# Rotary tables in memory of their own and loaded early, with a reworked start of the attention phase: first query sums on the Vector engine and a new order of work in the first slot

A Trainium2 kernel in raw Bass, reviewed for correctness before it was run.

## The reference

~~~python
import numpy as np
import jax
import jax.numpy as jnp
def _softmax(x, axis=-1):
    return jax.nn.softmax(x, axis=axis)
def _gelu(x):
    return jax.nn.gelu(x, approximate=True)
def _silu(x):
    return jax.nn.silu(x)
def _sigmoid(x):
    return jax.nn.sigmoid(x)
def _layernorm(x, axis=-1, eps=1e-05):
    m = jnp.mean(x, axis=axis, keepdims=True)
    v = jnp.var(x, axis=axis, keepdims=True)
    return (x - m) / jnp.sqrt(v + eps)
def _scatter_add(tgt, idx, src, axis=0):
    return tgt.at[idx].add(src)
def _segment_sum(src, seg, n):
    return jax.ops.segment_sum(src, seg, n)
kernel_name = 'mk_prb_d1_jaxref_r8_3fcf5b'
def setup_inputs(seed: int=0):
    np.random.seed(seed)
    _w = jnp.asarray
    def _L0_attn_setup():
        import math
        import jax, jax.numpy as jnp
        import numpy as np
        NUM_HEADS = 32
        NUM_KV_HEADS = 8
        HEAD_DIM = 128
        HIDDEN = 512
        ROPE_THETA = 500000.0
        ROPE_FACTOR = 8.0
        HIGH_FF = 4.0
        LOW_FF = 1.0
        ORIG_MAX_POS = 1024
        def _llama3_inv_freq():
            inv = 1.0 / ROPE_THETA ** (np.arange(0, HEAD_DIM, 2, dtype=np.float32) / HEAD_DIM)
            wavelen = 2.0 * np.pi / inv
            low_wl = ORIG_MAX_POS / LOW_FF
            high_wl = ORIG_MAX_POS / HIGH_FF
            inv_scaled = np.where(wavelen > low_wl, inv / ROPE_FACTOR, inv)
            smooth = (ORIG_MAX_POS / wavelen - LOW_FF) / (HIGH_FF - LOW_FF)
            smoothed = (1.0 - smooth) / ROPE_FACTOR * inv + smooth * inv
            is_medium = (wavelen <= low_wl) & (wavelen >= high_wl)
            return jnp.asarray(np.where(is_medium, smoothed, inv_scaled), dtype=jnp.float32)
        def _rotate_half(x):
            h = x.shape[-1] // 2
            return jnp.concatenate([-x[..., h:], x[..., :h]], axis=-1)
        key = jax.random.key(seed)
        ks = jax.random.split(key, 5)
        s = 0.02
        return {'x': jax.random.normal(ks[0], (1, 256, HIDDEN), dtype=jnp.float32), 'Wq': jax.random.normal(ks[1], (NUM_HEADS * HEAD_DIM, HIDDEN), dtype=jnp.float32) * s, 'Wk': jax.random.normal(ks[2], (NUM_KV_HEADS * HEAD_DIM, HIDDEN), dtype=jnp.float32) * s, 'Wv': jax.random.normal(ks[3], (NUM_KV_HEADS * HEAD_DIM, HIDDEN), dtype=jnp.float32) * s, 'Wo': jax.random.normal(ks[4], (HIDDEN, NUM_HEADS * HEAD_DIM), dtype=jnp.float32) * s}
    _L0_attn_in = _L0_attn_setup()
    def _L0_ffn_setup():
        import jax, jax.numpy as jnp
        import numpy as np
        DIM = 512
        INTER = 128
        E = 16
        GROUPS = 4
        LIM = 2
        K = 2
        SHARED_INTER = 2 * INTER
        SCALE = 1.0
        key = jax.random.key(seed)
        ks = jax.random.split(key, 16)
        def n(k, shape, s=0.02):
            return jax.random.normal(k, shape, jnp.float32) * s
        return {'x': jax.random.normal(ks[0], (1, 256, DIM), jnp.float32), 'router_w': n(ks[1], (DIM, E)), 'router_b': n(ks[2], (E,)), 'router_bias': n(ks[3], (E,), 1.0), 'ew1': n(ks[4], (E, DIM, INTER)), 'eb1': n(ks[5], (E, INTER)), 'ew2': n(ks[6], (E, DIM, INTER)), 'eb2': n(ks[7], (E, INTER)), 'ew3': n(ks[8], (E, INTER, DIM)), 'eb3': n(ks[9], (E, DIM)), 'sw1': n(ks[10], (DIM, SHARED_INTER)), 'sb1': n(ks[11], (SHARED_INTER,)), 'sw2': n(ks[12], (DIM, SHARED_INTER)), 'sb2': n(ks[13], (SHARED_INTER,)), 'sw3': n(ks[14], (SHARED_INTER, DIM)), 'sb3': n(ks[15], (DIM,))}
    _L0_ffn_in = _L0_ffn_setup()
    _d = {'L0_attn_x': _L0_attn_in['x'], 'L0_attn_Wq': _L0_attn_in['Wq'], 'L0_attn_Wk': _L0_attn_in['Wk'], 'L0_attn_Wv': _L0_attn_in['Wv'], 'L0_attn_Wo': _L0_attn_in['Wo'], 'L0_ffn_router_w': _L0_ffn_in['router_w'], 'L0_ffn_router_b': _L0_ffn_in['router_b'], 'L0_ffn_router_bias': _L0_ffn_in['router_bias'], 'L0_ffn_ew1': _L0_ffn_in['ew1'], 'L0_ffn_eb1': _L0_ffn_in['eb1'], 'L0_ffn_ew2': _L0_ffn_in['ew2'], 'L0_ffn_eb2': _L0_ffn_in['eb2'], 'L0_ffn_ew3': _L0_ffn_in['ew3'], 'L0_ffn_eb3': _L0_ffn_in['eb3'], 'L0_ffn_sw1': _L0_ffn_in['sw1'], 'L0_ffn_sb1': _L0_ffn_in['sb1'], 'L0_ffn_sw2': _L0_ffn_in['sw2'], 'L0_ffn_sb2': _L0_ffn_in['sb2'], 'L0_ffn_sw3': _L0_ffn_in['sw3'], 'L0_ffn_sb3': _L0_ffn_in['sb3']}
    _x0 = _d['L0_attn_x']
    _d['L0_attn_x'] = jax.random.normal(jax.random.fold_in(jax.random.key(seed), 1), (2, 512, 512), dtype=_x0.dtype)
    del _x0
    return _d
def reference(L0_attn_x, L0_attn_Wq, L0_attn_Wk, L0_attn_Wv, L0_attn_Wo, L0_ffn_router_w, L0_ffn_router_b, L0_ffn_router_bias, L0_ffn_ew1, L0_ffn_eb1, L0_ffn_ew2, L0_ffn_eb2, L0_ffn_ew3, L0_ffn_eb3, L0_ffn_sw1, L0_ffn_sb1, L0_ffn_sw2, L0_ffn_sb2, L0_ffn_sw3, L0_ffn_sb3):
    def _L0_attn_ref(x, Wq, Wk, Wv, Wo):
        import math
        import jax, jax.numpy as jnp
        import numpy as np
        NUM_HEADS = 32
        NUM_KV_HEADS = 8
        HEAD_DIM = 128
        HIDDEN = 512
        ROPE_THETA = 500000.0
        ROPE_FACTOR = 8.0
        HIGH_FF = 4.0
        LOW_FF = 1.0
        ORIG_MAX_POS = 1024
        def _llama3_inv_freq():
            inv = 1.0 / ROPE_THETA ** (np.arange(0, HEAD_DIM, 2, dtype=np.float32) / HEAD_DIM)
            wavelen = 2.0 * np.pi / inv
            low_wl = ORIG_MAX_POS / LOW_FF
            high_wl = ORIG_MAX_POS / HIGH_FF
            inv_scaled = np.where(wavelen > low_wl, inv / ROPE_FACTOR, inv)
            smooth = (ORIG_MAX_POS / wavelen - LOW_FF) / (HIGH_FF - LOW_FF)
            smoothed = (1.0 - smooth) / ROPE_FACTOR * inv + smooth * inv
            is_medium = (wavelen <= low_wl) & (wavelen >= high_wl)
            return jnp.asarray(np.where(is_medium, smoothed, inv_scaled), dtype=jnp.float32)
        def _rotate_half(x):
            h = x.shape[-1] // 2
            return jnp.concatenate([-x[..., h:], x[..., :h]], axis=-1)
        B, T, _ = x.shape
        G = NUM_HEADS // NUM_KV_HEADS
        q = jnp.einsum('bth,oh->bto', x, Wq).reshape(B, T, NUM_HEADS, HEAD_DIM).transpose(0, 2, 1, 3)
        k = jnp.einsum('bth,oh->bto', x, Wk).reshape(B, T, NUM_KV_HEADS, HEAD_DIM).transpose(0, 2, 1, 3)
        v = jnp.einsum('bth,oh->bto', x, Wv).reshape(B, T, NUM_KV_HEADS, HEAD_DIM).transpose(0, 2, 1, 3)
        inv_freq = _llama3_inv_freq()
        pos = jnp.arange(T, dtype=jnp.float32)
        freqs = pos[:, None] * inv_freq[None, :]
        emb = jnp.concatenate([freqs, freqs], axis=-1)
        cos, sin = (jnp.cos(emb), jnp.sin(emb))
        q = q * cos + _rotate_half(q) * sin
        k = k * cos + _rotate_half(k) * sin
        qg = q.reshape(B, NUM_KV_HEADS, G, T, HEAD_DIM)
        scale = 1.0 / math.sqrt(HEAD_DIM)
        scores = jnp.einsum('bkgtd,bksd->bkgts', qg, k) * scale
        causal = jnp.tril(jnp.ones((T, T), dtype=bool))
        scores = jnp.where(causal, scores, -jnp.inf)
        attn = jax.nn.softmax(scores, axis=-1)
        out = jnp.einsum('bkgts,bksd->bkgtd', attn, v)
        out = out.reshape(B, NUM_HEADS, T, HEAD_DIM).transpose(0, 2, 1, 3).reshape(B, T, NUM_HEADS * HEAD_DIM)
        return jnp.einsum('bto,ho->bth', out, Wo)
    def _L0_ffn_ref(x, router_w, router_b, router_bias, ew1, eb1, ew2, eb2, ew3, eb3, sw1, sb1, sw2, sb2, sw3, sb3):
        import jax, jax.numpy as jnp
        import numpy as np
        DIM = 512
        INTER = 128
        E = 16
        GROUPS = 4
        LIM = 2
        K = 2
        SHARED_INTER = 2 * INTER
        SCALE = 1.0
        shape = x.shape
        xt = x.reshape(-1, DIM)
        T = xt.shape[0]
        logits = xt @ router_w + router_b
        scores = jax.nn.softmax(logits.astype(jnp.float32), axis=-1) + router_bias
        g = scores.reshape(T, GROUPS, E // GROUPS)
        _, gidx = jax.lax.top_k(g.max(axis=-1), LIM)
        keep = jnp.zeros((T, GROUPS), bool).at[jnp.arange(T)[:, None], gidx].set(True)
        masked = jnp.where(keep[:, :, None], g, -jnp.inf).reshape(T, E)
        _, idx = jax.lax.top_k(masked, K)
        vals = (jnp.take_along_axis(scores, idx, axis=1) * SCALE).astype(x.dtype)
        gate = jnp.zeros((T, E), x.dtype).at[jnp.arange(T)[:, None], idx].add(vals)
        def step(y, p):
            w1, b1, w2, b2, w3, b3, ge = p
            h = jax.nn.silu(xt @ w1 + b1) * (xt @ w2 + b2)
            return (y + ge[:, None] * (h @ w3 + b3), None)
        y, _ = jax.lax.scan(step, jnp.zeros_like(xt), (ew1, eb1, ew2, eb2, ew3, eb3, gate.T))
        z = jax.nn.silu(xt @ sw1 + sb1) * (xt @ sw2 + sb2) @ sw3 + sb3
        return (y + z).reshape(shape)
    x = L0_attn_x
    xn = _layernorm(x, axis=-1)
    x = x + _L0_attn_ref(xn, L0_attn_Wq, L0_attn_Wk, L0_attn_Wv, L0_attn_Wo) + _L0_ffn_ref(xn, L0_ffn_router_w, L0_ffn_router_b, L0_ffn_router_bias, L0_ffn_ew1, L0_ffn_eb1, L0_ffn_ew2, L0_ffn_eb2, L0_ffn_ew3, L0_ffn_eb3, L0_ffn_sw1, L0_ffn_sb1, L0_ffn_sw2, L0_ffn_sb2, L0_ffn_sw3, L0_ffn_sb3)
    return x
_drawn_inputs = setup_inputs
def setup_inputs(seed=0):
    import zlib
    import numpy as np
    out = dict(_drawn_inputs(seed))
    spreads = {}
    factors = {'L0_attn_Wq': 4.271,
     'L0_attn_Wk': 4.181,
     'L0_ffn_router_w': 8.0,
     'L0_ffn_router_b': 184.084,
     'L0_ffn_eb1': 8.0,
     'L0_ffn_eb2': 8.0,
     'L0_ffn_sb1': 36.075,
     'L0_ffn_sb2': 34.934,
     'L0_ffn_sb3': 2.862}
    for name, (base, spread) in spreads.items():
        noise = np.random.default_rng([zlib.crc32(name.encode()), seed]).standard_normal(out[name].shape)
        drawn = base * np.exp(spread * noise) if base else spread * noise
        out[name] = jnp.asarray(drawn.astype(out[name].dtype))
    for name, factor in factors.items():
        out[name] = (out[name] * factor).astype(out[name].dtype)
    return out
~~~

## The kernel before

This version passed the check below.

Parts that the change does not touch are left out, as marked.

~~~python
from contextlib import ExitStack
import numpy as np
import concourse.bass as bass
from concourse import mybir
F32 = mybir.dt.float32
F32R = mybir.dt.float32r
BF16 = mybir.dt.bfloat16
ALU = mybir.AluOpType
ACT = mybir.ActivationFunctionType
AX_X = mybir.AxisListType.X
P = 128
B, T, D = 2, 512, 512
TB = T // P
NB = B * TB
HC = D // P
HEADS, KV = 32, 8
G = HEADS // KV
E, GROUPS, TOPG, TOPK = 16, 4, 2, 2
EG = E // GROUPS
SLOTS = E + 2
PAIRS = SLOTS // 2
EPS = 1e-5
BIG = 3.0e38
MASKED = -1.0e38
TR_BANKS, ROUTE_BANK, GATE_BANKS = (5, 6), 7, (4, 5)
LT_BANKS = (3, 4)
UP_BANKS, LIN_BANKS, DOWN_BANKS = (0, 1), (2, 3), (4, 5, 6, 7)
B3_BANKS = UP_BANKS + LIN_BANKS
S_BANKS, PROJ_BANK, OUT_BANK, PT_BANKS, OT_BANK = (0, 1, 2), 3, 4, (5, 6), 7
FIRST_Q_BANKS, FIRST_KV_BANKS, FIRST_KT_BANK = (0, 1, 4, 5), (2, 3), 6
SHARE = [((0, 1), (2, 3)), ((0, 1), (2, 3)), ((0,), (1,), (2,), (3,)), ((0,), (1,), (2,), (3,))]
HALVES = [((0,), (1,)), ((0,), (1,)), ((0, 1), (2, 3)), ((0, 1), (2, 3))]
USES = 12
USE0 = [0, 2, 4, 8]
TRS = 10
TR0 = [0, 1, 3, 6]
Q_SLOT, Q_ORDER = (4, 0, 1, 3), (1, 2, 5, 6)
K_SLOT, K_ORDER, V_SLOT, V_ORDER = 2, 3, 4, 4
def wait_count(eng, sem, value):
    if not isinstance(value, int) or value > 0:
        eng.wait_ge(sem, value)
def count(per_step, g, b, k):
    return (2 * per_step) * g + (per_step * b + k)
def block_before(g, b, i, n=1):
    i -= n
    return (g, b, i) if i >= 0 else (g, 0, i + TB) if b else (g - 1, 1, i + TB)
def build(nc, x, wq, wk, wv, wo, experts, eb3, router_w, router_b, router_bias,
          q_cos, q_sin, k_rot, out):
    gate_rows = nc.dram_tensor("gate_rows", (E, B * T), F32).ap()
    xt = x.rearrange("(n p) d -> n p d", p=P)
    ot = out.rearrange("(n p) d -> n p d", p=P)
    with ExitStack() as ctx:
        def sb(name, shape, dt=F32, stack=ctx):
            return stack.enter_context(nc.sbuf_tensor(name, shape, dt))
        def sem(name):
            return ctx.enter_context(nc.semaphore(name))
        y = sb("y", [P, NB, D])
        xT_hi = sb("xT_hi", [P, HC, B * T], F32R)
        xT_lo = sb("xT_lo", [P, HC, B * T], F32R)
        ident = sb("ident", [P, P])
        ident16 = sb("ident16", [P, P], BF16)
        causal = sb("causal", [P, P], BF16)
        bank = [ctx.enter_context(nc.psum_tensor(f"bank{i}", [P, 512], F32)) for i in range(8)]
        raw = sb("raw", [P, 5, D])
        wq_hi = sb("wq_hi", [P, G, D], F32R)
        wq_lo = sb("wq_lo", [P, G, D], F32R)
        wkv_hi = sb("wkv_hi", [P, HC, 2, P], F32R)
        wkv_lo = sb("wkv_lo", [P, HC, 2, P], F32R)
        early = ExitStack()
        with ExitStack() as stage1:
            xn = sb("xn", [P, NB, D], stack=stage1)
        h_hi = sb("h_hi", [P, 2, B, T], F32R, early)
        h_lo = sb("h_lo", [P, 2, B, T], F32R, early)
        stats = sb("stats", [P, NB, 6], stack=early)
        mv = sb("mv", [P, NB, 2], stack=early)
        lnt = sb("lnt", [P, 4, NB], stack=early)
        rw = sb("rw", [P, HC, E], stack=early)
        rw_hi = sb("rw_hi", [P, HC, E], F32R, early)
        rw_lo = sb("rw_lo", [P, HC, E], F32R, early)
        rb = sb("rb", [P, 2, E], stack=early)
# ... lines 81 to 84 left out
        grp = sb("grp", [P, 3, NB, GROUPS], stack=early)
        beat = sb("beat", [P, 2, NB, E, E], stack=early)
        before = sb("before", [P, E, E], stack=early)
        gates = sb("gates", [P, NB, P], stack=early)
        gT = sb("gT", [P, B * T], stack=early)
        gT_hi = sb("gT_hi", [P, B * T], F32R, early)
        gT_lo = sb("gT_lo", [P, B * T], F32R, early)
        b3 = sb("b3", [P, D], stack=early)
        b3_hi = sb("b3_hi", [P, D], F32R, early)
        b3_lo = sb("b3_lo", [P, D], F32R, early)
        eraw = sb("eraw", [P, 2, 3 * D + 2], stack=early)
        ew_hi = sb("ew_hi", [P, 2, 3, D], F32R, early)
        ew_lo = sb("ew_lo", [P, 2, 3, D], F32R, early)
        ebias = sb("ebias", [P, 2, 2], stack=early)
        gate = sb("gate", [P, 2, B * T], stack=early)
        act_out = sb("act_out", [P, 2, T], stack=early)
        hid = sb("hid", [P, 2, T], stack=early)
        early.close()
        qc = sb("qc", [P, T])
        qs = sb("qs", [P, T])
        kr = sb("kr", [P, TB, 3, 64])
        wo_hi = sb("wo_hi", [P, G, D], F32R)
        wo_lo = sb("wo_lo", [P, G, D], F32R)
        q_hi = sb("q_hi", [P, B, G, T], F32R)
        q_lo = sb("q_lo", [P, B, G, T], F32R)
        kT_hi = sb("kT_hi", [P, B, T], F32R)
        kT_lo = sb("kT_lo", [P, B, T], F32R)
        v_hi = sb("v_hi", [P, B, TB, P], F32R)
        v_lo = sb("v_lo", [P, B, TB, P], F32R)
        rot = sb("rot", [P, 3, T])
        krot = sb("krot", [P, 2, 2, P])
        ksum = sb("ksum", [P, TB, P])
        prob = sb("prob", [P, 2, G, T])
        pT_hi = sb("pT_hi", [P, 2, G * P], F32R)
        pT_lo = sb("pT_lo", [P, 2, G * P], F32R)
        oT_hi = sb("oT_hi", [P, 2, G, P], F32R)
        oT_lo = sb("oT_lo", [P, 2, G, P], F32R)
        nmax = sb("nmax", [P, TB * G])
        psum_row = sb("psum_row", [P, TB * G])
# ... lines 124 to 139 left out
        up_psum, silu_ok, lin_ok, h_ok = sem("up_psum"), sem("silu_ok"), sem("lin_ok"), sem("h_ok")
        h_hi_ok, h_split, down_psum, down_added = sem("h_hi_ok"), sem("h_split"), sem("down_psum"), sem("down_added")
        tables_in = sem("tables_in")
        raw_in = [sem(f"raw_in{s}") for s in range(5)]
        w_hi_ok, w_split, wo_hi_ok, wo_split = sem("w_hi_ok"), sem("w_split"), sem("wo_hi_ok"), sem("wo_split")
        q_psum, q_turned, q_summed, q_hi_ok, q_split = (sem(n) for n in ("q_psum", "q_turned", "q_summed", "q_hi_ok", "q_split"))
        kv_psum, k_turned, k_summed, v_hi_ok, v_split = (sem(n) for n in ("kv_psum", "k_turned", "k_summed", "v_hi_ok", "v_split"))
        kT_psum, kT_hi_ok, kT_split = sem("kT_psum"), sem("kT_hi_ok"), sem("kT_split")
# ... lines 148 to 153 left out
        EXPERTS_DONE = NB * PAIRS
        @block.sync
        def _(sp):
            def load(slot, src):
                sp.dma_start(raw[:, slot, :], src).then_inc(raw_in[slot], 16)
            for n in range(NB):
                sp.dma_start(y[:, n, :], xt[n]).then_inc(x_in[n], 16)
            sp.dma_start(rw[:, :, :], router_w.rearrange("(c p) e -> p c e", p=P)).then_inc(small_in, 16)
            sp.dma_start(rb[:, 0, :], router_b.partition_broadcast(P)).then_inc(small_in, 16)
            sp.dma_start(rb[:, 1, :], router_bias.partition_broadcast(P)).then_inc(small_in, 16)
            sp.wait_ge(b3_zero, 1)
            sp.dma_start(b3[0:E + 1, :], eb3).then_inc(small_in, 16)
            for s in range(2):
                sp.dma_start(eraw[:, s, :], experts[s]).then_inc(eraw_in[s], 16)
            sp.wait_ge(gT_copied, 1)
            sp.dma_start(gate_rows, gT[0:E, :]).then_inc(gate_stored, 16)
            sp.wait_ge(gate_stored, 16)
            for h in range(G):
                load(Q_SLOT[h], wq[h])
            load(K_SLOT, wk[0])
            with sp.Fori(1, PAIRS) as q:
                for s in range(2):
                    sp.wait_ge(ew_split, 6 * q + (s - 1))
                    sp.dma_start(eraw[:, s, :], experts[bass.ds(2 * q + s, 1), :, :].rearrange("a p n -> (a p) n"))\
                      .then_inc(eraw_in[s], 16)
                for s in range(2):
                    sp.wait_ge(lin_ok, 4 * q + (s - 1))
                    sp.dma_start(gate[:, s, :], gate_rows[bass.ds(2 * q + (s - 2), 1), :].partition_broadcast(P)
                                 .rearrange("p a t -> p (a t)")).then_inc(gate_in[s], 16)
            sp.wait_ge(w_split, 1)
            load(V_SLOT, wv[0])
            sp.wait_ge(down_psum, EXPERTS_DONE)
            sp.dma_start(qc[:, :], q_cos).then_inc(tables_in, 16)
            sp.dma_start(qs[:, :], q_sin).then_inc(tables_in, 16)
            sp.dma_start(kr[:, :, :, :], k_rot).then_inc(tables_in, 16)
            def key_head(g, more):
                def row(t, n):
                    return t[bass.ds(n, 1), :, :].rearrange("a p n -> (a p) n")
                for c, order in enumerate((Q_ORDER[1], Q_ORDER[2], K_ORDER, Q_ORDER[3])):
                    sp.wait_ge(w_split, 6 * g + order)
                    load(c, row(wo, G * g + c))
                if more:
                    sp.wait_ge(w_split, 6 * g + V_ORDER)
                    load(Q_SLOT[0], row(wq, G * g + G))
                    sp.wait_ge(wo_split, 4 * g + 1)
                    load(Q_SLOT[1], row(wq, G * g + (G + 1)))
                    sp.wait_ge(wo_split, 4 * g + 3)
                    load(Q_SLOT[2], row(wq, G * g + (G + 2)))
                    load(K_SLOT, row(wk, g + 1))
                    sp.wait_ge(wo_split, 4 * g + 4)
                    load(Q_SLOT[3], row(wq, G * g + (G + 3)))
                    sp.wait_ge(w_split, 6 * g + (6 + Q_ORDER[0]))
                    load(V_SLOT, row(wv, g + 1))
# ... lines 207 to 214 left out
        def _(pool):
# ... lines 216 to 232 left out
            def expert_weights(q):
# ... lines 234 to 243 left out
                for s in range(2):
                    wait_count(pool, down_psum, 8 * q)
                    pool.sem_inc(pool_free, 1)
                    split(ew_hi[:, s, 2, :], ew_lo[:, s, 2, :], eraw[:, s, 2 * D:3 * D],
                          ew_hi_ok, ew_split, 6 * q + (5 + s))
            expert_weights(0)
            with pool.Fori(1, PAIRS) as q:
                expert_weights(q)
            def add_q(g, b, h):
                pool.wait_ge(q_turned, count(4, g, b, h + 1))
                wait_count(pool, q_split, count(4, g, b, h))
                nc.gpsimd.tensor_tensor(rot[:, 2, :], rot[:, 0, :], rot[:, 1, :], ALU.add).then_inc(q_summed, 1)
            def add_k(g, b, i):
                pool.wait_ge(k_turned, count(2, g, b, i + 1))
                nc.gpsimd.tensor_tensor(ksum[:, 2 * i:2 * i + 2, :], krot[:, 0], krot[:, 1], ALU.add)\
                    .then_inc(k_summed, 1)
            def split_q(g, h, used):
# ... lines 261 to 267 left out
                pool.wait_ge(raw_in[slot], 32 * g + (16, 32)[kv])
                pool.sem_inc(pool_free, 1)
                src = raw[:, slot, :].rearrange("p (c o) -> p c o", c=HC)
                split(wkv_hi[:, :, kv, :], wkv_lo[:, :, kv, :], src, w_hi_ok, w_split, 6 * g + order)
            def normalise(g, b, i):
                pool.wait_ge(rsum_ok, count(4, g, b, i + 1))
                pool.sem_inc(pool_free, 1)
                for h in range(G):
                    row = prob[:, i % 2, h, 0:P * (i + 1)]
                    last = nc.gpsimd.tensor_scalar(row, row, rsum[:, G * i + h:G * i + h + 1], 1.0, ALU.mult, ALU.mult)
                last.then_inc(prob_ok, 1)
            split_q(0, 0, 0)
            split_q(0, 1, 0)
            split_kv(0, 0, 0)
            split_kv(0, 1, 0)
            split_q(0, 2, 0)
            split_q(0, 3, 0)
            add_k(0, 0, 0)
            add_q(0, 0, 0)
            add_k(0, 0, 1)
            add_q(0, 0, 1)
            add_q(0, 0, 2)
            add_q(0, 0, 3)
            def step(g, b, more):
                ng, nb = (g, 1) if b == 0 else (g + 1, 0)
                feeds = more or b == 0
                for i in range(TB):
                    if feeds and i:
                        add_q(ng, nb, i - 1)
                    normalise(g, b, i)
                    if feeds and i < 2:
                        add_k(ng, nb, i)
                    if feeds and i == TB - 1:
                        add_q(ng, nb, i)
                    if more:
                        if (b, i) == (0, 1):
                            split_q(g + 1, 0, count(4, g, 1, 1))
                        if (b, i) == (0, 2):
                            split_q(g + 1, 1, count(4, g, 1, 2))
                            split_kv(g + 1, 0, count(2, g, 1, 2))
                        if (b, i) == (0, 3):
# ... lines 309 to 318 left out
        def _(act):
# ... lines 320 to 348 left out
            with act.Fori(1, PAIRS) as q:
                pair(q)
            def hi_q(g, b, h):
                act.wait_ge(q_summed, count(4, g, b, h + 1))
                nc.scalar.activation(q_hi[:, b, h, :], rot[:, 2, :], ACT.Copy).then_inc(q_hi_ok, 1)
            def hi_v(g, b, i, at=PROJ_BANK):
                act.wait_ge(k_turned, count(2, g, b, i + 1))
                if i == 0:
                    wait_count(act, pv_done, count(TRS, g, b, TR0[TB - 1] + 2 - 2 * TRS))
                src = bank[at].rearrange("p (n k o) -> p n k o", n=2, k=2)[:, :, 1, :]
                nc.scalar.activation(v_hi[:, b, 2 * i:2 * i + 2, :], src, ACT.Copy).then_inc(v_hi_ok, 1)
            def hi_kT(g, b, at=PROJ_BANK):
                act.wait_ge(kT_psum, count(1, g, b, 1))
                nc.scalar.activation(kT_hi[:, b, :], bank[at][:, :], ACT.Copy).then_inc(kT_hi_ok, 1)
            def exps(g, b, i, m):
                use = USE0[i] + m
                act.wait_ge(max_ok, count(USES, g, b, use + 1))
# ... lines 366 to 371 left out
            def hi_oT(pg, pb, pi):
                act.wait_ge(pv_done, count(TRS, pg, pb, TR0[pi] + pi + 1))
                wait_count(act, o_psum, count(4 * G, pg, pb, G * (pi - 1)))
                nc.scalar.activation(oT_hi[:, pi % 2], bank[OT_BANK].rearrange("p (h t) -> p h t", h=G), ACT.Copy)\
                    .then_inc(oT_hi_ok, 1)
            def hi_pT(g, b, n):
                act.wait_ge(pT_psum, count(TRS, g, b, n + 1))
                wait_count(act, pv_done, count(TRS, g, b, n - 1))
                nc.scalar.activation(pT_hi[:, n % 2, :], bank[PT_BANKS[n % 2]][:, :], ACT.Copy).then_inc(pT_hi_ok, 1)
            hi_v(0, 0, 0, FIRST_KV_BANKS[0])
            hi_v(0, 0, 1, FIRST_KV_BANKS[1])
            hi_q(0, 0, 0)
            hi_q(0, 0, 1)
            hi_kT(0, 0, FIRST_KT_BANK)
            hi_q(0, 0, 2)
            hi_q(0, 0, 3)
            def hi_wo(g, c):
                if not isinstance(g, int) or g > 0:
                    act.wait_ge(o_psum, 32 * g + (c - 3))
                act.wait_ge(raw_in[c], 32 * g + 32)
                nc.scalar.activation(wo_hi[:, c, :], raw[:, c, :], ACT.Copy).then_inc(wo_hi_ok, 1)
            def slot(g, b, i, more, begun):
                following = (g, 1) if b == 0 else (g + 1, 0)
                feeds = more or b == 0
                last = block_before(g, b, i)
                values = [last[:2] + (TR0[last[2]] + j,) for j in range(last[2] + 1)] if begun else []
                if i == 0:
                    if begun:
                        hi_q(g, b, TB - 1)
                        hi_pT(*values[0])
                    exps(g, b, 0, 0)
                    if begun:
                        hi_pT(*values[1])
                    exps(g, b, 0, 1)
                    for v in values[2:]:
                        hi_pT(*v)
                    if feeds:
                        hi_v(*following, 0)
                if i == 1:
                    hi_pT(*values[0])
                    exps(g, b, 1, 0)
                    if b == 0:
                        hi_wo(g, 0)
                    exps(g, b, 1, 1)
                    if b == 0:
                        hi_wo(g, 1)
                if i >= 2:
                    exps(g, b, i, 0)
                    hi_pT(*values[0])
                    exps(g, b, i, 1)
                    hi_pT(*values[1])
                    for v in values[2:]:
                        hi_pT(*v)
                    exps(g, b, i, 2)
                    if feeds and i == 2:
                        hi_kT(*following)
                    exps(g, b, i, 3)
                if feeds and i:
                    hi_q(*following, i - 1)
                if feeds and i == 1:
                    hi_v(*following, 1)
                if begun:
                    hi_oT(*last)
                if b == 0 and i == 1:
                    hi_wo(g, 2)
                    hi_wo(g, 3)
            def key_head(g, more, first=False):
                for n in range(B * TB):
                    slot(g, n // TB, n % TB, more, n > 0 or not first)
            key_head(0, True, first=True)
            with act.Fori(1, KV - 1) as g:
                key_head(g, True)
            key_head(KV - 1, False)
            for j in range(TB):
                hi_pT(KV - 1, 1, TR0[TB - 1] + j)
            hi_oT(KV - 1, 1, TB - 1)
        @block.vector
        def _(dve):
# ... lines 450 to 464 left out
            var, std, inv, tmp = (lnt[:, k, :] for k in range(4))
            nc.vector.tensor_scalar(var, mv[:, :, 1], EPS, None, ALU.add).then_inc(var_ready, 1)
            dve.wait_ge(std_ready, 1)
            link(nc.vector.reciprocal(inv, std))
# ... lines 469 to 487 left out
            def hidden(q, t):
# ... lines 489 to 496 left out
                nc.vector.scalar_tensor_tensor(h, bank[LIN_BANKS[t % 2]][:, :], ebias[:, s, 1:2],
                                               gate[:, s, b * T:(b + 1) * T], ALU.add, ALU.mult).then_inc(lin_ok, 1)
                dve.wait_ge(lin_ok, 4 * q + (t + 1))
                dve.wait_ge(silu_ok, 4 * q + (t + 1))
# ... lines 501 to 517 left out
            link(nc.vector.tensor_tensor(score, score, over_blocks(rb[:, 1, :]), ALU.add))
            def top(result, v, n, k, between=lambda t: None):
                v_i = v.unsqueeze(3).broadcast_to([P, NB, n, n])
                v_j = v.unsqueeze(2).broadcast_to([P, NB, n, n])
# ... lines 522 to 544 left out
            def add_down(q, b):
                for k in range(TB):
                    n = TB * b + k
                    dve.wait_ge(down_psum, 8 * q + (n + 1))
                    nc.vector.tensor_tensor(y[:, n, :], y[:, n, :], bank[DOWN_BANKS[n % 4]][:, :], ALU.add)\
                        .then_inc(down_added, 1)
# ... lines 551 to 567 left out
            add_down(PAIRS - 1, 1)
            dve.wait_ge(tables_in, 48)
            def turn_q1(g, b, h, at=PROJ_BANK):
                dve.wait_ge(q_psum, count(4, g, b, h + 1))
                wait_count(dve, q_summed, count(4, g, b, h))
                nc.vector.tensor_tensor(rot[:, 0, :], bank[at][:, :], qc[:, :], ALU.mult)
            def turn_q2(g, b, h, at=PROJ_BANK):
                q = bank[at]
                nc.vector.tensor_tensor(rot[0:64, 1, :], q[64:128, :], qs[64:128, :], ALU.mult)
                nc.vector.tensor_tensor(rot[64:128, 1, :], q[0:64, :], qs[0:64, :], ALU.mult).then_inc(q_turned, 1)
            def lo_q(g, b, h):
                dve.wait_ge(q_hi_ok, count(4, g, b, h + 1))
                nc.vector.tensor_tensor(q_lo[:, b, h, :], rot[:, 2, :], q_hi[:, b, h, :].bitcast(F32), ALU.subtract)\
                    .then_inc(q_split, 1)
            def turn_k(g, b, i, at=PROJ_BANK):
                k = bank[at].rearrange("p (n k f o) -> p n k f o", n=2, k=2, f=2)[:, :, 0]
                table = kr[:, 2 * i:2 * i + 2]
                one, two = (krot[:, m].rearrange("p n (f o) -> p n f o", f=2) for m in range(2))
                dve.wait_ge(kv_psum, count(2, g, b, i + 1))
# ... lines 587 to 589 left out
                nc.vector.tensor_tensor(two[:, :, 1, :], k[:, :, 0, :], table[:, :, 2, :], ALU.mult)\
                    .then_inc(k_turned, 1)
            def lo_v(g, b, i, at=PROJ_BANK):
                src = bank[at].rearrange("p (n k o) -> p n k o", n=2, k=2)[:, :, 1, :]
                dve.wait_ge(v_hi_ok, count(2, g, b, i + 1))
                nc.vector.tensor_tensor(v_lo[:, b, 2 * i:2 * i + 2, :], src, v_hi[:, b, 2 * i:2 * i + 2, :].bitcast(F32),
                                        ALU.subtract).then_inc(v_split, 1)
            def lo_kT(g, b, at=PROJ_BANK):
                dve.wait_ge(kT_hi_ok, count(1, g, b, 1))
                nc.vector.tensor_tensor(kT_lo[:, b, :], bank[at][:, :], kT_hi[:, b, :].bitcast(F32),
                                        ALU.subtract).then_inc(kT_split, 1)
            def maxima(g, b, i, m):
                heads = SHARE[i][m]
                use, k = USE0[i] + m, len(heads)
# ... lines 604 to 606 left out
                nc.vector.tensor_reduce(nmax[:, col:col + k], s, AX_X, ALU.max, negate=True).then_inc(max_ok, 1)
            def inverse_sums(g, b, i):
                dve.wait_ge(exps_ok, count(USES, g, b, USE0[i] + len(SHARE[i])))
                nc.vector.reciprocal(rsum[:, G * i:G * i + G], psum_row[:, G * i:G * i + G]).then_inc(rsum_ok, 1)
            def lo_oT(pg, pb, pi):
                dve.wait_ge(oT_hi_ok, count(4, pg, pb, pi + 1))
                nc.vector.tensor_tensor(oT_lo[:, pi % 2], bank[OT_BANK].rearrange("p (h t) -> p h t", h=G),
                                        oT_hi[:, pi % 2].bitcast(F32), ALU.subtract).then_inc(oT_split, 1)
            def add_out(pg, pb, pi):
                dve.wait_ge(o_psum, count(4 * G, pg, pb, G * (pi + 1)))
                n = TB * pb + pi
                nc.vector.tensor_tensor(y[:, n, :], y[:, n, :], bank[OUT_BANK][:, :], ALU.add).then_inc(o_added, 1)
            def lo_pT(g, b, n):
                dve.wait_ge(pT_hi_ok, count(TRS, g, b, n + 1))
                nc.vector.tensor_tensor(pT_lo[:, n % 2, :], bank[PT_BANKS[n % 2]][:, :],
                                        pT_hi[:, n % 2, :].bitcast(F32), ALU.subtract).then_inc(pT_split, 1)
            turn_k(0, 0, 0, FIRST_KV_BANKS[0])
            lo_v(0, 0, 0, FIRST_KV_BANKS[0])
            turn_k(0, 0, 1, FIRST_KV_BANKS[1])
            lo_v(0, 0, 1, FIRST_KV_BANKS[1])
            for h in range(G):
                turn_q1(0, 0, h, FIRST_Q_BANKS[h])
                turn_q2(0, 0, h, FIRST_Q_BANKS[h])
                if h == 2:
                    lo_kT(0, 0, FIRST_KT_BANK)
                lo_q(0, 0, h)
            def lo_wo(g, c):
                dve.wait_ge(wo_hi_ok, 4 * g + (c + 1))
                nc.vector.tensor_tensor(wo_lo[:, c, :], raw[:, c, :], wo_hi[:, c, :].bitcast(F32),
                                        ALU.subtract).then_inc(wo_split, 1)
            def slot(g, b, i, more, begun, begun2):
                following = (g, 1) if b == 0 else (g + 1, 0)
                feeds = more or b == 0
                last = block_before(g, b, i)
                values = [last[:2] + (TR0[last[2]] + j,) for j in range(last[2] + 1)] if begun else []
                if feeds and i == 1:
                    turn_q1(*following, 0)
                maxima(g, b, i, 0)
                if i == 0:
                    if begun:
                        lo_q(g, b, TB - 1)
                    for v in values[:2]:
                        lo_pT(*v)
                    maxima(g, b, 0, 1)
                    for v in values[2:3]:
                        lo_pT(*v)
                    inverse_sums(g, b, 0)
                    for v in values[3:]:
                        lo_pT(*v)
                    if feeds:
                        turn_k(*following, 0)
                        lo_v(*following, 0)
                if i == 1:
                    if feeds:
                        turn_q2(*following, 0)
                    lo_pT(*values[0])
                    maxima(g, b, 1, 1)
                    if b == 0:
                        lo_wo(g, 0)
                    inverse_sums(g, b, 1)
                    if feeds:
                        turn_k(*following, 1)
                        lo_q(*following, 0)
                        lo_v(*following, 1)
                    if b == 0:
                        lo_wo(g, 1)
                if i >= 2:
                    if feeds:
                        turn_q1(*following, i - 1)
                    maxima(g, b, i, 1)
                    lo_pT(*values[0])
                    if feeds:
                        turn_q2(*following, i - 1)
                    lo_pT(*values[1])
                    maxima(g, b, i, 2)
                    for v in values[2:]:
                        lo_pT(*v)
                    maxima(g, b, i, 3)
                    if feeds and i == 2:
                        lo_kT(*following)
                    inverse_sums(g, b, i)
                    if feeds:
                        lo_q(*following, i - 1)
                if feeds and i == 3:
                    turn_q1(*following, 3)
                    turn_q2(*following, 3)
                if begun:
                    lo_oT(*last)
                if b == 0 and i == 1:
                    lo_wo(g, 2)
                    lo_wo(g, 3)
                if begun2:
                    add_out(*block_before(g, b, i, 2))
            def key_head(g, more, first=False):
                for n in range(B * TB):
                    slot(g, n // TB, n % TB, more, n > 0 or not first, n > 1 or not first)
            key_head(0, True, first=True)
            with dve.Fori(1, KV - 1) as g:
# ... lines 705 to 712 left out
        def _(pe):
# ... lines 714 to 769 left out
            def down(q, b):
# ... lines 771 to 773 left out
                for k in range(TB):
# ... lines 775 to 777 left out
                    product(bank[DOWN_BANKS[n % 4]][:, :],
                            [(h_hi[:, s, b, cols], h_lo[:, s, b, cols], ew_hi[:, s, 2, :], ew_lo[:, s, 2, :])
                             for s in range(2)]).then_inc(down_psum, 1)
            up(0, 0)
            logits_by_token()
# ... lines 783 to 798 left out
            down(PAIRS - 1, 1)
            def project_q(g, b, h, c, weights, at=None):
                span = slice(b * T, (b + 1) * T)
                if c == 0 and weights:
                    pe.wait_ge(w_split, 6 * g + Q_ORDER[h])
                if c == 0 and at is None:
# ... lines 805 to 808 left out
                    else:
                        pe.wait_ge(q_turned, count(4, g, b, 3))
                q, col = bank[PROJ_BANK if at is None else at][:, :], slice(c * P, (c + 1) * P)
                nc.tensor.matmul(q, wq_lo[:, h, col], xT_hi[:, c, span], start=c == 0, stop=False)
                nc.tensor.matmul(q, wq_hi[:, h, col], xT_lo[:, c, span], start=False, stop=False)
                last = nc.tensor.matmul(q, wq_hi[:, h, col], xT_hi[:, c, span], start=False, stop=c == HC - 1)
                if c == HC - 1:
                    last.then_inc(q_psum, 1)
            def project_kv(g, b, i, k, weights, at=None):
                if weights and k == 0:
                    pe.wait_ge(w_split, 6 * g + V_ORDER)
                if at is None and k == 0:
                    pe.wait_ge(q_turned, count(4, g, b, i))
                n = TB * b + 2 * i + k
                cols = slice(n * P, (n + 1) * P)
# ... lines 824 to 827 left out
                if k == 1:
                    last.then_inc(kv_psum, 1)
            def transpose_k(g, b, at=None):
                if at is None:
                    pe.wait_ge(q_turned, count(4, g, b, 2))
                pe.wait_ge(k_summed, count(2, g, b, 2))
                for k in range(TB):
                    last = nc.tensor.transpose(bank[PROJ_BANK if at is None else at][:, k * P:(k + 1) * P], ksum[:, k, :], ident[:, :])
                last.then_inc(kT_psum, 1)
            def scores(g, b, i, half):
                if i == 0:
                    pe.wait_ge(kT_split, count(1, g, b, 1))
                    pe.wait_ge(q_split, count(4, g, b, (2, 4)[half]))
                width = max(256, P * (i + 1))
                cols = slice(i * P, (i + 1) * P)
# ... lines 843 to 854 left out
            def transpose_p(g, b, i, j):
# ... lines 856 to 862 left out
                last.then_inc(pT_psum, 1)
            def values(g, b, i, j):
                n = TR0[i] + j
                pe.wait_ge(pT_split, count(TRS, g, b, n + 1))
# ... lines 867 to 871 left out
                nc.tensor.matmul(bank[OT_BANK][:, :], a_hi, c_hi, start=False, stop=j == i).then_inc(pv_done, 1)
            def project_out(pg, pb, pi, h, wo_of=None):
                if wo_of is not None:
                    pe.wait_ge(wo_split, 4 * wo_of + (h + 1))
                if h == 0:
# ... lines 877 to 884 left out
            pe.wait_ge(lin_ok, 4 * PAIRS)
            project_kv(0, 0, 0, 0, True, FIRST_KV_BANKS[0])
            project_kv(0, 0, 0, 1, True, FIRST_KV_BANKS[0])
            for h in range(G):
                if h == 0:
                    project_kv(0, 0, 1, 0, True, FIRST_KV_BANKS[1])
                    project_kv(0, 0, 1, 1, True, FIRST_KV_BANKS[1])
                if h == 2:
                    pe.wait_ge(down_added, EXPERTS_DONE)
                    transpose_k(0, 0, FIRST_KT_BANK)
                for c in range(HC):
                    project_q(0, 0, h, c, True, FIRST_Q_BANKS[h])
            def slot(g, b, i, more, begun, begun2):
                ng, nb = (g, 1) if b == 0 else (g + 1, 0)
                last, last2 = block_before(g, b, i), block_before(g, b, i, 2)
                steps_q, steps_kv, steps_out = [], [], []
                if more or b == 0:
                    steps_q = [lambda c=c: project_q(ng, nb, i, c, b == 1) for c in range(HC)]
                    if i < 2:
                        steps_kv = [lambda k=k: project_kv(ng, nb, i, k, b == 1) for k in range(2)]
                    elif i == 2:
                        steps_kv = [lambda: transpose_k(ng, nb)]
                if begun2:
                    wo_of = g if b == 0 and i == 2 else None
                    steps_out = [lambda h=h: project_out(*last2, h, wo_of) for h in range(G)]
                out, kv, q = steps_out, steps_kv, steps_q
                if i == 0 and not begun:
                    ahead, between, rest = kv, [], q
                elif i == 0:
                    ahead, between = out[:2], [[], kv[:1], kv[1:], out[2:3]]
                    rest = out[3:] + q
                elif i == 1:
                    ahead, between, rest = [], [out[:2] + kv], out[2:] + q
                elif i == 2:
                    ahead, between, rest = [], [out[:2], kv], out[2:] + q
                else:
                    ahead, between, rest = [], [out[:1], q[:1], q[1:]], out[1:]
                n = last[2] + 1 if begun else 0
                scores(g, b, i, 0)
                for j in range(min(2, n)):
# ... lines 925 to 928 left out
                for j in range(len(between)):
                    for work in between[j]:
                        work()
                    if j < n:
                        values(*last, j)
                    if j + 2 < n:
                        transpose_p(*last, j + 2)
                for work in rest:
                    work()
            def key_head(g, more, first=False):
                for n in range(B * TB):
                    slot(g, n // TB, n % TB, more, n > 0 or not first, n > 1 or not first)
            key_head(0, True, first=True)
            with pe.Fori(1, KV - 1) as g:
# ... lines 943 to 947 left out
            for j in range(TB):
                project_out(KV - 1, 1, TB - 2, j)
                values(*last, j)
                if j + 2 < TB:
                    transpose_p(*last, j + 2)
            for h in range(G):
                project_out(*last, h)
def rotary_tables():
# ... lines 956 to 962 left out
    freq = np.where(medium, smoothed, scaled).astype(np.float32)
    angle = np.arange(T, dtype=np.float32)[:, None] * freq[None, :]
    cos, sin = np.cos(angle), np.sin(angle)
    scale = np.float32(1.0 / np.sqrt(P))
    q_cos = np.concatenate([cos.T, cos.T]) * scale
    q_sin = np.concatenate([sin.T, -sin.T]) * scale
    k_rot = np.stack([cos, -sin, sin], axis=1).reshape(TB, P, 3, half).transpose(1, 0, 2, 3)
    return [np.ascontiguousarray(a, dtype=np.float32) for a in (q_cos, q_sin, k_rot)]
def kernel(L0_attn_x, L0_attn_Wq, L0_attn_Wk, L0_attn_Wv, L0_attn_Wo, L0_ffn_router_w, L0_ffn_router_b,
# ... lines 972 to 1005 left out
    args = [nc.dram_tensor(k, a.shape, mybir.dt.from_np(a.dtype), kind="ExternalInput").ap()
            for k, a in arrays.items()]
    result = nc.dram_tensor("result", (B * T, D), F32, kind="ExternalOutput").ap()
# ... lines 1009 to 1012 left out
~~~

## The change

The change shortens the passage from the expert phase to attention. The rotary tables `qc`, `qs` and `kr` leave the memory shared with the expert buffers, so their loads can go out before the expert loop instead of after the last down projection. The four query sums of the first key head and batch move from GpSimd to the Vector engine, with each `lo_q` one step behind its turn. In the very first slot, the next batch's key and value work is placed between the two halves of the scores, and the first `project_kv` drops its wait on `q_turned`.

~~~diff
--- before.py
+++ after.py
@@ -58,8 +58,11 @@
         xT_hi = sb("xT_hi", [P, HC, B * T], F32R)
         xT_lo = sb("xT_lo", [P, HC, B * T], F32R)
         ident = sb("ident", [P, P])
         ident16 = sb("ident16", [P, P], BF16)
+        qc = sb("qc", [P, T])
+        qs = sb("qs", [P, T])
+        kr = sb("kr", [P, TB, 3, 64])
         causal = sb("causal", [P, P], BF16)
         bank = [ctx.enter_context(nc.psum_tensor(f"bank{i}", [P, 512], F32)) for i in range(8)]
         raw = sb("raw", [P, 5, D])
         wq_hi = sb("wq_hi", [P, G, D], F32R)
@@ -99,11 +102,8 @@
         gate = sb("gate", [P, 2, B * T], stack=early)
         act_out = sb("act_out", [P, 2, T], stack=early)
         hid = sb("hid", [P, 2, T], stack=early)
         early.close()
-        qc = sb("qc", [P, T])
-        qs = sb("qs", [P, T])
-        kr = sb("kr", [P, TB, 3, 64])
         wo_hi = sb("wo_hi", [P, G, D], F32R)
         wo_lo = sb("wo_lo", [P, G, D], F32R)
         q_hi = sb("q_hi", [P, B, G, T], F32R)
         q_lo = sb("q_lo", [P, B, G, T], F32R)
@@ -170,8 +170,11 @@
             sp.wait_ge(gate_stored, 16)
             for h in range(G):
                 load(Q_SLOT[h], wq[h])
             load(K_SLOT, wk[0])
+            sp.dma_start(qc[:, :], q_cos).then_inc(tables_in, 16)
+            sp.dma_start(qs[:, :], q_sin).then_inc(tables_in, 16)
+            sp.dma_start(kr[:, :, :, :], k_rot).then_inc(tables_in, 16)
             with sp.Fori(1, PAIRS) as q:
                 for s in range(2):
                     sp.wait_ge(ew_split, 6 * q + (s - 1))
                     sp.dma_start(eraw[:, s, :], experts[bass.ds(2 * q + s, 1), :, :].rearrange("a p n -> (a p) n"))\
@@ -181,12 +184,8 @@
                     sp.dma_start(gate[:, s, :], gate_rows[bass.ds(2 * q + (s - 2), 1), :].partition_broadcast(P)
                                  .rearrange("p a t -> p (a t)")).then_inc(gate_in[s], 16)
             sp.wait_ge(w_split, 1)
             load(V_SLOT, wv[0])
-            sp.wait_ge(down_psum, EXPERTS_DONE)
-            sp.dma_start(qc[:, :], q_cos).then_inc(tables_in, 16)
-            sp.dma_start(qs[:, :], q_sin).then_inc(tables_in, 16)
-            sp.dma_start(kr[:, :, :, :], k_rot).then_inc(tables_in, 16)
             def key_head(g, more):
                 def row(t, n):
                     return t[bass.ds(n, 1), :, :].rearrange("a p n -> (a p) n")
                 for c, order in enumerate((Q_ORDER[1], Q_ORDER[2], K_ORDER, Q_ORDER[3])):
@@ -282,13 +281,9 @@
             split_kv(0, 1, 0)
             split_q(0, 2, 0)
             split_q(0, 3, 0)
             add_k(0, 0, 0)
-            add_q(0, 0, 0)
             add_k(0, 0, 1)
-            add_q(0, 0, 1)
-            add_q(0, 0, 2)
-            add_q(0, 0, 3)
             def step(g, b, more):
                 ng, nb = (g, 1) if b == 0 else (g + 1, 0)
                 feeds = more or b == 0
                 for i in range(TB):
@@ -394,15 +389,17 @@
                 following = (g, 1) if b == 0 else (g + 1, 0)
                 feeds = more or b == 0
                 last = block_before(g, b, i)
                 values = [last[:2] + (TR0[last[2]] + j,) for j in range(last[2] + 1)] if begun else []
-                if i == 0:
-                    if begun:
-                        hi_q(g, b, TB - 1)
-                        hi_pT(*values[0])
+                if i == 0 and not begun:
                     exps(g, b, 0, 0)
-                    if begun:
-                        hi_pT(*values[1])
+                    hi_v(*following, 0)
+                    exps(g, b, 0, 1)
+                elif i == 0:
+                    hi_q(g, b, TB - 1)
+                    hi_pT(*values[0])
+                    exps(g, b, 0, 0)
+                    hi_pT(*values[1])
                     exps(g, b, 0, 1)
                     for v in values[2:]:
                         hi_pT(*v)
                     if feeds:
@@ -626,11 +623,16 @@
             lo_v(0, 0, 1, FIRST_KV_BANKS[1])
             for h in range(G):
                 turn_q1(0, 0, h, FIRST_Q_BANKS[h])
                 turn_q2(0, 0, h, FIRST_Q_BANKS[h])
+                if h > 0:
+                    lo_q(0, 0, h - 1)
                 if h == 2:
                     lo_kT(0, 0, FIRST_KT_BANK)
-                lo_q(0, 0, h)
+                dve.wait_ge(q_turned, h + 1)
+                wait_count(dve, q_split, h)
+                nc.vector.tensor_tensor(rot[:, 2, :], rot[:, 0, :], rot[:, 1, :], ALU.add).then_inc(q_summed, 1)
+            lo_q(0, 0, TB - 1)
             def lo_wo(g, c):
                 dve.wait_ge(wo_hi_ok, 4 * g + (c + 1))
                 nc.vector.tensor_tensor(wo_lo[:, c, :], raw[:, c, :], wo_hi[:, c, :].bitcast(F32),
                                         ALU.subtract).then_inc(wo_split, 1)
@@ -641,11 +643,15 @@
                 values = [last[:2] + (TR0[last[2]] + j,) for j in range(last[2] + 1)] if begun else []
                 if feeds and i == 1:
                     turn_q1(*following, 0)
                 maxima(g, b, i, 0)
-                if i == 0:
-                    if begun:
-                        lo_q(g, b, TB - 1)
+                if i == 0 and not begun:
+                    turn_k(*following, 0)
+                    maxima(g, b, 0, 1)
+                    lo_v(*following, 0)
+                    inverse_sums(g, b, 0)
+                elif i == 0:
+                    lo_q(g, b, TB - 1)
                     for v in values[:2]:
                         lo_pT(*v)
                     maxima(g, b, 0, 1)
                     for v in values[2:3]:
@@ -900,9 +906,10 @@
                 steps_q, steps_kv, steps_out = [], [], []
                 if more or b == 0:
                     steps_q = [lambda c=c: project_q(ng, nb, i, c, b == 1) for c in range(HC)]
                     if i < 2:
-                        steps_kv = [lambda k=k: project_kv(ng, nb, i, k, b == 1) for k in range(2)]
+                        steps_kv = [lambda k=k: project_kv(ng, nb, i, k, b == 1, None if begun else PROJ_BANK)
+                                    for k in range(2)]
                     elif i == 2:
                         steps_kv = [lambda: transpose_k(ng, nb)]
                 if begun2:
                     wo_of = g if b == 0 and i == 2 else None
~~~

## The check

The check is the build for the chip, then a run in the instruction-level simulator with its race detector on. The run must end, and the outputs must be finite and agree with the reference within bounds. The ways it can end:

A. it passes
B. a data race: two accesses to the same memory (SBUF, PSUM or DRAM) that nothing orders, a PSUM bank conflict among them
C. a semaphore race: a wait that different increments can meet, or an increment or clear that is not ordered with a wait and can change what the wait sees
D. deadlock or hang: instructions wait on each other for ever, whether the build finds the cycle, the simulator stops, or the run times out
E. NaN or inf turns up in an output or on the way
F. wrong values: finite, but they differ from the reference by more than the check allows
G. a read of memory that was never written or still holds another tile's data, or an access out of bounds
H. the build refuses the kernel: no space, an operand or instruction that the hardware rules do not allow, or a check of the builder such as low-precision accumulation
I. the chip stops the program with an error

## The review, before the run

**Memory aliasing.** Moving 7 KiB out of the late region shifts every later buffer down against the expert buffers. `wo_hi` now lies over `h_hi`, and `rot`, `krot` and `ksum` over `eraw`.

The first late writes are the Vector engine's writes of `krot`. They come after `add_down(PAIRS - 1, 1)`, which waits `down_psum` up to 8·8+8 = 72, so every PE read of `h` and `ew` is over. PE in turn waited for GpSimd's splits. ScalarE's first late write, `hi_v(0, 0, 0)`, waits `k_turned`; GpSimd's first, `add_k`, does too. No late writer relied on the old offsets.

**Tables.** `qc`, `qs` and `kr` no longer share bytes with anything, so the removed SP wait on `down_psum` is not needed for them. `dve.wait_ge(tables_in, 48)` needs all three loads. The `wo` loads after it touch only `raw`, and each still waits for its `w_split`.

**Space.** Permanent buffers are now about 90 KiB, and the visible early ones about 108.7 KiB. That gives about 198.7 KiB plus four elided lines. The Trainium skill's SBUF page leaves about 208 KiB usable, so the elided routing buffers may take about 9 KiB. They are probably small; this cannot be closed fully from the text shown.

**`q_summed` now has two producers.** The Vector engine makes increments 1 to 4 and GpSimd the rest. GpSimd's first remaining `add_q(0, 1, 0)` waits `q_turned` ≥ 5 and `q_split` ≥ 4. Both come after the fourth Vector add, so the producers are ordered and the counts still match.

**The `rot` chain for h = 0..3.**
- The add waits `q_turned` ≥ h+1, which covers all three turn writes.
- It also waits `q_split` ≥ h, so `lo_q(h-1)`, and through `q_hi_ok` ScalarE's `hi_q(h-1)`, have finished with `rot[:, 2, :]`.
- `turn_q1` waits `q_summed` ≥ h before it overwrites `rot[:, 0, :]`; the Vector engine issued that increment one trip earlier.
- `lo_q(h-1)` needs `hi_q(h-1)`, which needs add h-1, already issued.
- At h = 2, `lo_kT` needs `hi_kT`, placed after `hi_q(0, 0, 1)`; its sum was issued at h = 1.
- `transpose_k` needs two `add_k`, which no longer sit behind an `add_q`.
- There is no cycle, and the final `lo_q(0, 0, TB - 1)` brings `q_split` to 4.

**Least trusted place: bank 3 without `q_turned` ≥ 4.** `at=PROJ_BANK` skips that wait in `project_kv(0, 1, 0, 0)`. Bank 3 last held `FIRST_KV_BANKS[1]`, read by `turn_k(0, 0, 1)`, `hi_v` and `lo_v(0, 0, 1)`.

PE first runs `scores(g, b, i, 0)`, which waits `kT_split` ≥ 1. `lo_kT` follows `lo_v(0, 0, 1)` on the Vector engine, and `lo_v` waited for ScalarE through `v_hi_ok`. All readers are therefore finished. Only n = 0 has `begun` false, so later slots keep the wait.

**Other first-use banks.** Score bank 0 is safe at `q_split` ≥ 2. Bank 1, and later bank 5, are covered by `q_split` ≥ 4. The delayed `lo_q` only strengthens these waits.

**First slot, progress.** PE issues the first scores and then the key/value projection, giving `kv_psum` = 3. The Vector engine runs `maxima` 0, `turn_k` (`k_turned` = 3), `maxima` 1, `lo_v`, `inverse_sums`. ScalarE runs `exps` 0, `hi_v`, `exps` 1. `hi_v` waits for `turn_k`, and `lo_v` waits for `hi_v`. `exps` 1 needs only `maxima` 1, which does not wait for `hi_v`. The `pv_done` target in `hi_v` is 10+8−20 = −2, so it waits for nothing. Bank 3 is read by Vector, then ScalarE, then Vector, ordered by `k_turned` and `v_hi_ok`.

**Key sums.** `add_k(0, 1, 0)` overwrites `ksum` after `k_turned` ≥ 3, which follows `lo_kT` and hence the PE transpose.

**Numerics.** The same fp32 additions run on another engine; shapes and start partitions agree.

Chances: A 90%, B 3%, C 2%, D 1%, E 0.5%, F 0.5%, G 0.5%, H 2%, I 0.5%.
Forecast: A.

## The result

The version passed the check.

## An earlier try

An earlier version of this change failed with a data race:

~~~text
RaceCondition: Single-core race (core 0)
WRITE(rot) without proper synchronization with prior op READ(rot) which is DVE instruction #275, but this WRITE is only synchronized with DVE instructions through #274.
Prior Instruction I-1748 : DVE TensorTensor wait:S[q_hi_ok]>=1 out=[dt.float32r@q_lo_set:[[4096, 128], [1, 512]]] in=[dt.float32@rot_set+1024:[[1536, 128], [1, 512]], dt.float32@q_hi_set:[[4096, 128], [1, 512]]] op=AluOpType.subtract  update:S[q_split]++1
Current Instruction I-1750 : DVE TensorTensor wait:S[q_turned]>=2 out=[dt.float32@rot_set+1024:[[1536, 128], [1, 512]]] in=[dt.float32@rot_set:[[1536, 128], [1, 512]], dt.float32@rot_set+512:[[1536, 128], [1, 512]]] op=AluOpType.add  update:S[q_summed]++1
~~~

From that version to this one:

~~~diff
--- before.py
+++ after.py
@@ -623,18 +623,19 @@
             lo_v(0, 0, 1, FIRST_KV_BANKS[1])
             for h in range(G):
                 turn_q1(0, 0, h, FIRST_Q_BANKS[h])
                 turn_q2(0, 0, h, FIRST_Q_BANKS[h])
                 if h > 0:
                     lo_q(0, 0, h - 1)
                 if h == 2:
                     lo_kT(0, 0, FIRST_KT_BANK)
                 dve.wait_ge(q_turned, h + 1)
+                wait_count(dve, q_split, h)
                 nc.vector.tensor_tensor(rot[:, 2, :], rot[:, 0, :], rot[:, 1, :], ALU.add).then_inc(q_summed, 1)
             lo_q(0, 0, TB - 1)
             def lo_wo(g, c):
                 dve.wait_ge(wo_hi_ok, 4 * g + (c + 1))
                 nc.vector.tensor_tensor(wo_lo[:, c, :], raw[:, c, :], wo_hi[:, c, :].bitcast(F32),
                                         ALU.subtract).then_inc(wo_split, 1)
             def slot(g, b, i, more, begun, begun2):
                 following = (g, 1) if b == 0 else (g + 1, 0)
                 feeds = more or b == 0
~~~

## Which parts matter

Each of these was run through the same check:

- the change without its part at lines 103 to 174 (from `qc = sb("qc", [P, T])`) of the kernel before: was refused by the build ("ValueError: Tensor name 'qc' already used (TensorDebugInfo(tensor_name='qc', format='NC', shape=VecI64([128, 512]))) /   line 1016, in kernel: build(nc, *args, result) /   line 106, in build: qc = sb("qc", [P, T])")
- the change without its part at lines 185 to 188 (from `sp.wait_ge(down_psum, EXPERTS_DONE)`) of the kernel before: failed with a data race ("RaceCondition: Single-core race (core 0) / READ(kr) without proper synchronization with prior op WRITE(kr) that updates tables_in to 96, but this READ only waited on tables_in >= 48. The prior op is SDMA packets on HWDGE queue of SP (qSPDynamicHW) engines 0,1,2,3,4,5,6,7,8,9,10,11,12,13,14,15 (#58 on engine 0). / Prior Instruction I-130 :  SP DMACopy out=[dt.float32@kr_set:[[768, 128], [1, 768]]] in=[dt.float32@k_rot_set:[[768, 128], [1, 768]]] queue=qSPDynamicHW mode=Copy oob_is_err=True cce_op=AluOpType.bypass single_packet=False ant_dge_precooked=True")
- the change without its part at lines 630 to 632 (from `if h == 2:`) of the kernel before: deadlocked ("DeadlockException: Deadlock detected! / simulate(): machine quiescent with 18 timeline(s) still parked — deadlock: /   core 0 I-1741: parked on SemWait { wait: SyncWait { sync_type: semaphore, id: 159, ant_name: Some("q_hi_ok"), wait_mode: sem_ge_imm, wait_value: Some(1), wait_reg: None }, receive_overhead_ns: 7 }")

## Why

**The `rot` chain on the Vector engine.** This place is decided by runs. `lo_q(0, 0, h - 1)` reads `rot[:, 2, :]`, and in the same trip the Vector engine's own add writes it again. What orders them is `wait_count(dve, q_split, h)`. `lo_q` increments `q_split`, so after `lo_q(0, 0, h - 1)` the count is h.

The earlier try lacked only that wait. Its race report names the subtraction waiting `q_hi_ok` ≥ 1 (that is `lo_q(0, 0, 0)`) and the add waiting `q_turned` ≥ 2, so h = 1. The wait covered Vector instructions through #274, and the reader was #275. Program order on one engine was not accepted as order.

**The add's place.** `hi_q(0, 0, 0)` waits `q_summed` ≥ 1, and `lo_q(0, 0, 0)` waits `q_hi_ok` ≥ 1. In the new loop the add for h stands before `lo_q` for h.

The run without that part kept the old `lo_q(0, 0, h)` while the GpSimd sums were gone. The Vector engine parked on `q_hi_ok` ≥ 1 in trip h = 0. The next `q_summed` increment in code order was GpSimd's `add_q(0, 1, 0)`, which waits `q_turned` ≥ 5 and stands behind `normalise(0, 0, 0)`. Both need Vector work that comes after the parked instruction.

**Two producers of `q_summed`.** The Vector engine gives increments 1 to 4. GpSimd's first remaining add waits `q_turned` ≥ 5 and `q_split` ≥ 4, so its increment cannot stand in for one of those four.

**Tables.** `qc`, `qs` and `kr` are now allocated among the permanent buffers, so their loads need no `down_psum` wait. Three loads of 16 give exactly the 48 in `dve.wait_ge(tables_in, 48)`. The run that kept the old loads as well reached 96, and the detector found the read of `kr` unordered with the second write.

The run without the part at lines 103 to 174 shows only that the tensor names clashed. Early loads into the old, shared place were not run.

**Bank 3 in the first slot.** Passing `PROJ_BANK` as `at` skips the `q_turned` ≥ 4 wait. PE has already passed `scores(g, b, i, 0)`, which waits `kT_split` ≥ 1. On the Vector engine `lo_kT` comes after `lo_v(0, 0, 1)`, which itself waited `v_hi_ok` ≥ 2. Every earlier reader of the bank is therefore done. Only slot n = 0 of the first key head has `begun` false.

**Order inside the first slot.** ScalarE runs `exps` 0, `hi_v`, `exps` 1. The Vector engine runs `maxima` 0, `turn_k`, `maxima` 1, `lo_v`, `inverse_sums`. Had only ScalarE been reordered, `inverse_sums` would wait for `exps` 1, which sits behind `hi_v`. `hi_v` waits for `turn_k`, which would sit behind `inverse_sums`. That is a deadlock by counting; not run.

**What is not settled.** The pass covers the shifted overlap of late and expert buffers, and the space, but no run isolates them. The bank-3 wait and the first-slot order were not removed one at a time in any run shown.

## On a chip

The pass leaves open whether the chip would corrupt data without the `q_split` wait: the Trainium skill's page on VectorE perf modes measures a stale read after a write on one engine, while the earlier try was a write after a read. Whether the change saves any time on a chip rests on nothing shown.

## The review in hindsight

The forecast of A was right. The step that the earlier try tests is "It also waits `q_split` ≥ h, so `lo_q(h-1)`, and through `q_hi_ok` ScalarE's `hi_q(h-1)`, have finished with `rot[:, 2, :]`." The earlier try, which lacked exactly that wait, failed with a race on exactly those bytes.

The review also counted `q_summed` across its two producers and showed that each add is issued before the `lo_q` that needs it. The deadlock run supports that second point.

Its least trusted place was bank 3, where its argument through `kT_split` and `lo_v(0, 0, 1)` agrees with the pass. The earlier try shows that the `rot` chain depends on the `q_split` wait: the review listed that wait as one order among several and did not say that program order on the Vector engine would not have satisfied the race detector.

Space was left open for a stated reason, the elided buffers. The build closed it.

## What to carry to other kernels

When work moves from one engine to the engine that also reads its result, keep or add the semaphore wait for the buffer's last reader: program order on that engine did not satisfy the race detector here. Move the producer, its consumers' order and the removal of the old producer together, since leaving one part behind deadlocked. When a load moves, count its semaphore again: a second copy of the loads raised the total from 48 to 96 and turned a correct wait into a race.
